# A change to a kernel

A Trainium2 kernel in raw Bass. Each change is traced through the code before it is run; then its result is given, and at the end why.

## The inputs

From the reference program:

~~~python
kernel_name = 'mk_flamingo_gated_d1_seqx_r8_45d129'
~~~

The reference program's inputs, by name, type and shape:

~~~text
x: float32 [2, 256, 256]
ctx_512: float32 [2, 512, 64]
g_xattn: float32 [1]
g_ffn: float32 [1]
L0_xattn_Wq: float32 [2048, 256]
L0_xattn_w_kc_q: float32 [16, 128, 192]
L0_xattn_w_kc_kv: float32 [16, 128, 64]
L0_xattn_W_qr: float32 [16, 192, 64]
L0_xattn_W_kr: float32 [16, 64, 64]
L0_xattn_Wo: float32 [256, 2048]
L0_ffn_gate_w: float32 [64, 256]
L0_ffn_gu_w: float32 [64, 128, 256]
L0_ffn_dp_w: float32 [64, 256, 64]
L0_ffn_sh_gate_w: float32 [64, 256]
L0_ffn_sh_up_w: float32 [64, 256]
L0_ffn_sh_down_w: float32 [256, 64]
L0_ffn_sh_gate1_w: float32 [1, 256]
~~~

## The kernel

This version passes the check below. Parts that the changes do not touch are left out, as marked.

~~~python
from contextlib import ExitStack
import concourse.bass as bass
from concourse import mybir
from concourse.alu_op_type import AluOpType as ALU
F32 = mybir.dt.float32
F32R = mybir.dt.float32r
ACT = mybir.ActivationFunctionType
AX = mybir.AxisListType.X
P = 128
B, S, DIM = 2, 256, 256
L, DC = 512, 64
H, HK, CQ, R = 16, 128, 192, 64
E, EI, TOPK = 64, 64, 8
LN_EPS = 1e-5
TOK = B * S
NT = TOK // P
NC = DIM // P
NS = S // P
NL = L // P
HP = H // 2
QH = CQ // 2
TILES = B * 2 * NS
EP = E // 2
NP = EP + 1
# ... lines 25 to 27 left out
GU = NC * 2 * P
FW = GU + DIM
RING = 4
CI, CC, CS, CZ = 0, P, P + NL * DC, P + 2 * NL * DC
CONSTS = CZ + E
def gated_cross_attention_moe(nc, x, ctx, consts, gains, w_fold_r, w_fold_a, w_fold_b, gate_w, shared_gate1, w_experts, out):
    with ExitStack() as stack:
        def sb(name, shape, dt=F32):
            return stack.enter_context(nc.sbuf_tensor(name, shape, dt))
        def sem(name):
            return stack.enter_context(nc.semaphore(name))
        bank = [stack.enter_context(nc.psum_tensor(f"bank{i}", [P, 512], F32)) for i in range(8)]
        x_sb = sb("x_sb", [P, NT, DIM])
        ctx_sb = sb("ctx_sb", [P, B, NL, DC])
        con = sb("con", [P, CONSTS])
        gain_raw = sb("gain_raw", [P, 2])
        gain = sb("gain", [P, 2])
        eps = sb("eps", [P, 1])
        gate_raw = sb("gate_raw", [P, NC, E])
        gate_hl = sb("gate_hl", [P, NC, 2, E], F32R)
        g1_raw = sb("g1_raw", [P, NC, P])
        g1_hi = sb("g1_hi", [P, NC, P], F32R)
        g1_lo = sb("g1_lo", [P, NC, P], F32R)
        stats = sb("stats", [P, NT, 6])
        meanvar = sb("meanvar", [P, NT, 2])
        stdev = sb("stdev", [P, NT])
        rstd = sb("rstd", [P, NT])
        normed = sb("normed", [P, NT, DIM])
        nT_hi = sb("nT_hi", [P, NC, TOK], F32R)
        nT_lo = sb("nT_lo", [P, NC, TOK], F32R)
# ... lines 58 to 69 left out
        Bout = sb("Bout", [P, HP, DIM])
        Q = [sb(f"Q{h}", [P, TOK], F32R) for h in range(2)]
# ... lines 72 to 75 left out
        probT = [[sb(f"probT{b}{h}", [P, NL, S]) for h in range(2)] for b in range(B)]
        ctxT = sb("ctxT", [P, HP, TOK])
        x1 = sb("x1", [P, NT, DIM])
        logit = sb("logit", [P, NT, E])
        top8 = sb("top8", [P, NT, TOPK])
        cut = sb("cut", [P, NT, E])
        shifted = sb("shifted", [P, NT, E])
# ... lines 83 to 89 left out
        ffn_raw = [sb(f"ffn_raw{i}", [P, FW]) for i in range(RING)]
        ffn_hi = [sb(f"ffn_hi{i}", [P, FW], F32R) for i in range(RING)]
        ffn_lo = [sb(f"ffn_lo{i}", [P, FW], F32R) for i in range(RING)]
        pick = [sb(f"pick{i}", [P, P], F32R) for i in range(RING)]
        act_g = [sb(f"act_g{i}", [P, TOK]) for i in range(2)]
        shared_g = sb("shared_g", [P, TOK])
        gu = [sb(f"gu{i}", [P, TOK]) for i in range(2)]
        weighted = [sb(f"weighted{i}", [P, TOK]) for i in range(2)]
        in_hi = [sb(f"in_hi{i}", [P, TOK], F32R) for i in range(2)]
# ... lines 99 to 102 left out
        cos = con[:, CC:CC + NL * DC].rearrange("p (l d) -> p l d", l=NL)
        sin = con[:, CS:CS + NL * DC].rearrange("p (l d) -> p l d", l=NL)
        stacked = con[:, CZ:CZ + E]
        names = """ctx_loaded con_loaded raw_r_loaded raw_a_loaded raw_b_loaded small_loaded out_stored
            eps_set stat1 mv1 sd1 rstd1 norm1 xT1 xhi1 xlo1
            rope_part rope_done rope_twin kT_made k_hi k_lo
            rT_made rT_copied F_made F_copied A_made A_hi_made A_lo_made B_made B_copied
            q_made q_hi q_lo scored max_made exp_made inv_made normalised transposed probT_copied
            attended ctx_copied gain_made gain_done
            out_made x1_made stat2 mv2 sd2 rstd2 norm2 xT2 xhi2 xlo2
            gate_hi gate_lo g1_split g1_rest logits_made logits_copied top_made cut_made shift_made chosen_made expl_made
            picked_made sum_made pinv_made route_made routeT_made routeT_hi routeT_lo
            w_hi w_lo pick_made gate_mm up_mm weight_mm silu_made shared_g_made gu_made weighted_made in_hi_made
            in_ready down_mm outT_copied outT_t fin_made""".split()
        s = {n: sem(n) for n in names}
        x_loaded = [sem(f"x_loaded{b}") for b in range(B)]
        ffn_loaded = [sem(f"ffn_loaded{i}") for i in range(RING)]
# ... lines 120 to 124 left out
        def tile_of(i):
            return i // (2 * NS), i // NS % 2, i % NS
        def dyn(ap3, t):
            return ap3[:, bass.ds(t, 1), :].rearrange("p a n -> p (a n)")
        @block.sync
        def _(sp):
            def load_r(t):
                sp.dma_start(raw_r[:, :], dyn(wr_r, t)).then_inc(s["raw_r_loaded"], 16)
            def load_a(t):
                sp.dma_start(raw_a[:, :], dyn(wa_r, t)).then_inc(s["raw_a_loaded"], 16)
            def load_b(t):
                sp.dma_start(raw_b[:, :], dyn(wb_r, t)).then_inc(s["raw_b_loaded"], 16)
# ... lines 137 to 169 left out
            def split_lo(slot, q):
                pool.wait_ge(s["w_hi"], q + 1)
                nc.gpsimd.tensor_tensor(ffn_lo[slot][:, :], ffn_raw[slot][:, :], ffn_hi[slot][:, :].bitcast(F32),
                                        ALU.subtract).then_inc(s["w_lo"], 1)
# ... lines 174 to 201 left out
        def _(act):
            def copy(dst, src, done):
                nc.scalar.activation(dst, src, ACT.Copy).then_inc(s[done], 1)
            for b in range(B):
                rows = slice(b * NS, (b + 1) * NS)
                act.wait_ge(s["mv1"], (b + 1) * NS)
                nc.scalar.activation(stdev[:, rows], meanvar[:, rows, 1], ACT.Sqrt,
                                     bias=eps[:, 0:1]).then_inc(s["sd1"], 1)
            def fold_hi(t):
                act.wait_ge(s["A_made"], t + 1)
                copy(A_hi[:, :, :], bank[6][:, 0:NC * P].rearrange("p (c n) -> p c n", c=NC), "A_hi_made")
            def split_nT_hi(tt, b, made, done):
                act.wait_ge(s[made], tt + 1)
                copy(nT_hi[:, :, tt * P:(tt + 1) * P], bank[b][:, 0:NC * P].rearrange("p (c n) -> p c n", c=NC), done)
            def K_split_hi(b):
                act.wait_ge(s["kT_made"], b + 1)
                copy(K_hi[:, b, :], bank[2 * b][:, :], "k_hi")
            def q_hi(t, h):
                act.wait_ge(s["q_made"], t + 1)
                copy(Q[h][0:DC, :], bank[5][DC * h:DC * h + DC, :], "q_hi")
            fold_hi(0)
            for tt in range(NT):
                split_nT_hi(tt, 1 + tt, "xT1", "xhi1")
            K_split_hi(0)
            act.preload_act_table(ACT.Exp)
            act.wait_ge(s["small_loaded"], 48)
            copy(gate_hl[:, :, 0, :], gate_raw[:, :, :], "gate_hi")
            copy(g1_hi[:, :, :], g1_raw[:, :, :], "g1_split")
            nc.scalar.activation(gain[:, :], gain_raw[:, :], ACT.Tanh).then_inc(s["gain_done"], 1)
            q_hi(0, 0)
            def exponentials(t, i):
                act.wait_ge(s["max_made"], t * TILES + i + 1)
                nc.scalar.activation(prob[i % 4][:, :], bank[i % 2][:, :], ACT.Exp, bias=nmax[:, i:i + 1],
                                     accum_out=rsum[:, i:i + 1]).then_inc(s["exp_made"], 1)
            def copy_probT(t, i):
                b, h, sc = tile_of(i)
                act.wait_ge(s["transposed"], t * TILES + i + 1)
                copy(probT[b][h][:, :, sc * P:(sc + 1) * P], bank[2 + i % 2][:, :].rearrange("p (l n) -> p l n", l=NL),
                     "probT_copied")
            def copy_ctx(t, b):
                act.wait_ge(s["attended"], t * B + b + 1)
                copy(dyn(ctxT[:, :, b * S:(b + 1) * S], t), bank[4][:, 0:S], "ctx_copied")
            def pair(t, first, last):
                for i in range(TILES):
                    if i == 0:
                        q_hi(t, 1)
                    if i == 1 and first:
                        K_split_hi(1)
                    if i == 6 and not last:
                        q_hi(t + 1, 0)
                    exponentials(t, i)
                    if i >= 2:
                        copy_probT(t, i - 2)
                    elif not first:
                        copy_probT(t - 1, TILES + i - 2)
                    if not first and i in (1, 5):
                        copy_ctx(t - 1, i // 4)
                    if not last:
                        if i == 3:
                            fold_hi(t + 1)
            pair(0, True, False)
            with act.Fori(1, HP - 1) as t:
                pair(t, False, False)
            pair(HP - 1, False, True)
            copy_probT(HP - 1, TILES - 2)
            copy_probT(HP - 1, TILES - 1)
            copy_ctx(HP - 1, 0)
            copy_ctx(HP - 1, 1)
            def weights_hi(slot, q):
                act.wait_ge(ffn_loaded[slot], (q // RING) * 16 + 16)
                copy(ffn_hi[slot][:, :], ffn_raw[slot][:, :], "w_hi")
            weights_hi(0, 0)
            weights_hi(1, 1)
            for tt in range(NT):
                act.wait_ge(s["mv2"], tt + 1)
                nc.scalar.activation(stdev[:, tt:tt + 1], meanvar[:, tt, 1:2], ACT.Sqrt,
                                     bias=eps[:, 0:1]).then_inc(s["sd2"], 1)
                if tt:
                    split_nT_hi(tt - 1, 4 + (tt - 1) % 2, "xT2", "xhi2")
            act.preload_act_table(ACT.Exp)
            split_nT_hi(NT - 1, 4 + (NT - 1) % 2, "xT2", "xhi2")
            act.wait_ge(s["shift_made"], 1)
            nc.scalar.activation(expl[:, :, :], shifted[:, :, :], ACT.Exp).then_inc(s["expl_made"], 1)
            act.wait_ge(s["weight_mm"], 1)
            nc.scalar.activation(shared_g[:, :], bank[4][:, :], ACT.Sigmoid).then_inc(s["shared_g_made"], 1)
            act.preload_act_table(ACT.Silu)
            def silu(j, q, first=False):
                act.wait_ge(s["gate_mm"], q + 1)
                if not first:
                    act.wait_ge(s["gu_made"], q - 1)
                nc.scalar.activation(act_g[j % 2][:, :], bank[j % 2][:, :], ACT.Silu).then_inc(s["silu_made"], 1)
            def make_pick(slot, q):
                src = stacked[:, bass.ds((q - 1) * 2, 2)]
                nc.scalar.activation(pick[slot][:, :].rearrange("p (e n) -> p e n", e=2),
                                     src.unsqueeze(2).to_broadcast([P, 2, EI]), ACT.Copy).then_inc(s["pick_made"], 1)
            def ffn_pair(j, q):
                silu(j, q)
            silu(0, 0, first=True)
            act.wait_ge(s["routeT_made"], 1)
            copy(routeT[0:E, :], bank[5][0:E, :], "routeT_hi")
            make_pick(1, 1)
            make_pick(2, 2)
            weights_hi(2, 2)
            def step(j, q, ahead=True):
                silu(j, q)
                if ahead:
                    act.wait_ge(s["down_mm"], q - 1)
                    slot = (j + 2) % RING
                    act.wait_ge(ffn_loaded[slot], ((j + 2) // RING) * 16 + (q - j) * (16 // RING) + 16)
                    copy(ffn_hi[slot][:, :], ffn_raw[slot][:, :], "w_hi")
                    make_pick(slot, q + 2)
            silu(1, 1, first=True)
            act.wait_ge(ffn_loaded[3], 16)
            copy(ffn_hi[3][:, :], ffn_raw[3][:, :], "w_hi")
            make_pick(3, 3)
            for j in range(2, RING):
                step(j, j)
            step(RING, RING)
            with act.Fori(1, (NP - 1) // RING - 1) as u:
                for j in range(1, RING + 1):
                    step(j, u * RING + j)
            for q in range(NP - RING, NP):
                step((q - 1) % RING + 1 if False else q, q, ahead=q + 2 < NP)
            for c in range(NC):
                act.wait_ge(s["down_mm"], NP)
                if c == 0:
                    copy(outT[:, c, :], bank[6 + c][:, :], "outT_copied")
        @block.vector
        def _(dve):
            v = nc.vector
            def hold(name, n):
                dve.wait_ge(s[name], n)
            v.memset(eps[:, :], LN_EPS).then_inc(s["eps_set"], 1)
            def copy_rT(t):
                hold("rT_made", t + 1)
                v.tensor_copy(rT[:, :], bank[6][:, 0:HK]).then_inc(s["rT_copied"], 1)
            def copy_F(t):
                hold("F_made", t + 1)
                v.tensor_copy(foldF[:, 0, :], bank[6][:, 0:DC]).then_inc(s["F_copied"], 1)
                v.tensor_copy(foldF[:, 1, :], bank[7][:, 0:DC]).then_inc(s["F_copied"], 1)
            def copy_B(t):
                hold("B_made", t + 1)
                v.tensor_copy(dyn(Bout, t), bank[7][:, DIM:2 * DIM]).then_inc(s["B_copied"], 1)
            def fold_lo(t):
                hold("A_hi_made", t + 1)
                v.tensor_tensor(A_lo[:, :, :], bank[6][:, 0:NC * P].rearrange("p (c n) -> p c n", c=NC),
                                A_hi[:, :, :].bitcast(F32), ALU.subtract).then_inc(s["A_lo_made"], 1)
            def q_lo(t, h):
                hold("q_hi", 2 * t + h + 1)
                v.tensor_tensor(Q[h][DC:P, :], bank[5][DC * h:DC * h + DC, :], Q[h][0:DC, :].bitcast(F32),
                                ALU.subtract).then_inc(s["q_lo"], 1)
            def split_nT_lo(tt, b, hi, done):
                hold(hi, tt + 1)
                v.tensor_tensor(nT_lo[:, :, tt * P:(tt + 1) * P],
                                bank[b][:, 0:NC * P].rearrange("p (c n) -> p c n", c=NC),
                                nT_hi[:, :, tt * P:(tt + 1) * P].bitcast(F32), ALU.subtract).then_inc(s[done], 1)
            def K_split_lo(b):
                hold("k_hi", b + 1)
                v.tensor_tensor(K_lo[:, b, :], bank[2 * b][:, :], K_hi[:, b, :].bitcast(F32),
                                ALU.subtract).then_inc(s["k_lo"], 1)
            def variances(b):
                dve.wait_ge(x_loaded[b], 16)
                for tt in range(b * NS, (b + 1) * NS):
                    v.bn_stats(stats[:, tt, :], x_sb[:, tt, :]).then_inc(s["stat1"], 1)
                for tt in range(b * NS, (b + 1) * NS):
                    hold("stat1", tt + 1)
                    v.bn_aggr(meanvar[:, tt, :], stats[:, tt, :]).then_inc(s["mv1"], 1)
            def normed_rows(b):
                rows = slice(b * NS, (b + 1) * NS)
                hold("sd1", b + 1)
                v.reciprocal(rstd[:, rows], stdev[:, rows]).then_inc(s["rstd1"], 1)
                hold("rstd1", b + 1)
                for tt in range(b * NS, (b + 1) * NS):
                    v.tensor_scalar(normed[:, tt, :], x_sb[:, tt, :], meanvar[:, tt, 0:1], rstd[:, tt:tt + 1],
                                    ALU.subtract, ALU.mult).then_inc(s["norm1"], 1)
            copy_rT(0)
            variances(0)
            copy_F(0)
            variances(1)
            normed_rows(0)
            normed_rows(1)
            fold_lo(0)
            for tt in range(2):
                split_nT_lo(tt, 1 + tt, "xhi1", "xlo1")
            hold("rope_part", 3)
            v.tensor_tensor(kv[:, 0:NL, 1, :], turned[:, 0:NL, :], rot[:, 0:NL, :], ALU.add).then_inc(s["rope_twin"], 1)
            for tt in range(2, NT):
                split_nT_lo(tt, 1 + tt, "xhi1", "xlo1")
# ... lines 390 to 392 left out
            def row_max(t, i):
                hold("scored", t * TILES + i + 1)
                v.tensor_reduce(nmax[:, i:i + 1], bank[i % 2][:, :], AX, ALU.max, negate=True).then_inc(s["max_made"], 1)
            def invert(t, i):
                hold("exp_made", t * TILES + i + 1)
                v.reciprocal(rinv[:, i:i + 1], rsum[:, i:i + 1]).then_inc(s["inv_made"], 1)
            def normalise(t, i):
                hold("inv_made", t * TILES + i + 1)
                v.tensor_scalar(prob[i % 4][:, :], prob[i % 4][:, :], rinv[:, i:i + 1], None,
                                ALU.mult).then_inc(s["normalised"], 1)
            def pair(t, first, last):
                for i in range(TILES):
                    row_max(t, i)
                    if i:
                        normalise(t, i - 1)
                    else:
                        if not first:
                            normalise(t - 1, TILES - 1)
                        q_lo(t, 1)
                    if first and i == 1:
                        K_split_lo(1)
                    if not last:
                        if i == 0:
                            copy_rT(t + 1)
                        if i == 1:
                            copy_F(t + 1)
                        if i == 2:
                            copy_B(t + 1)
                        if i == 3:
                            fold_lo(t + 1)
                        if i == 6:
                            q_lo(t + 1, 0)
                    invert(t, i)
# ... lines 426 to 428 left out
            pair(HP - 1, False, True)
            normalise(HP - 1, TILES - 1)
            hold("gain_done", 1)
            for tt in range(NT):
                hold("out_made", tt + 1)
                v.scalar_tensor_tensor(out=x1[:, tt, :], in0=bank[tt % 2][:, 0:DIM], scalar=gain[:, 0:1],
                                       in1=x_sb[:, tt, :], op0=ALU.mult, op1=ALU.add).then_inc(s["x1_made"], 1)
                hold("x1_made", tt + 1)
                v.bn_stats(stats[:, tt, :], x1[:, tt, :]).then_inc(s["stat2"], 1)
                hold("stat2", tt + 1)
                v.bn_aggr(meanvar[:, tt, :], stats[:, tt, :]).then_inc(s["mv2"], 1)
                hold("sd2", tt + 1)
                v.reciprocal(rstd[:, tt:tt + 1], stdev[:, tt:tt + 1]).then_inc(s["rstd2"], 1)
                hold("rstd2", tt + 1)
                v.tensor_scalar(normed[:, tt, :], x1[:, tt, :], meanvar[:, tt, 0:1], rstd[:, tt:tt + 1],
                                ALU.subtract, ALU.mult).then_inc(s["norm2"], 1)
                if tt:
                    split_nT_lo(tt - 1, 4 + (tt - 1) % 2, "xhi2", "xlo2")
            split_nT_lo(NT - 1, 4 + (NT - 1) % 2, "xhi2", "xlo2")
            hold("logits_made", 1)
            v.tensor_copy(logit[:, :, :], bank[2][:, 0:NT * E].rearrange("p (t e) -> p t e", t=NT))\
                .then_inc(s["logits_copied"], 1)
            hold("logits_copied", 1)
            for tt in range(NT):
                v.max(top8[:, tt, :], logit[:, tt, :]).then_inc(s["top_made"], 1)
            hold("top_made", NT)
            v.tensor_tensor(shifted[:, :, :], logit[:, :, :], top8[:, :, 0:1].to_broadcast([P, NT, E]),
                            ALU.subtract).then_inc(s["shift_made"], 1)
            for tt in range(NT):
                v.match_replace(cut[:, tt, :], top8[:, tt, :], logit[:, tt, :], -3.0e38).then_inc(s["cut_made"], 1)
            hold("cut_made", NT)
            v.tensor_tensor(chosen[:, :, :], cut[:, :, :], logit[:, :, :], ALU.not_equal).then_inc(s["chosen_made"], 1)
            hold("chosen_made", 1)
            hold("expl_made", 1)
            v.tensor_tensor(picked[:, :, :], expl[:, :, :], chosen[:, :, :], ALU.mult).then_inc(s["picked_made"], 1)
            hold("picked_made", 1)
            v.tensor_reduce(psumw[:, :], picked[:, :, :], AX, ALU.add).then_inc(s["sum_made"], 1)
            hold("sum_made", 1)
            v.reciprocal(pinv[:, :], psumw[:, :]).then_inc(s["pinv_made"], 1)
            hold("pinv_made", 1)
            v.tensor_tensor(route[:, :, :], picked[:, :, :], pinv[:, :].unsqueeze(2).to_broadcast([P, NT, E]),
                            ALU.mult).then_inc(s["route_made"], 1)
            def inner(j, q, first=False, weight=None):
                hold("silu_made", q + 1)
                hold("up_mm", q + 1)
                v.tensor_tensor(gu[j % 2][:, :], act_g[j % 2][:, :], bank[2 + j % 2][:, :],
                                ALU.mult).then_inc(s["gu_made"], 1)
                if weight is None:
                    hold("weight_mm", q + 1)
                hold("gu_made", q + 1)
                v.tensor_tensor(weighted[j % 2][:, :], gu[j % 2][:, :],
                                bank[4 + j % 2][:, :] if weight is None else weight, ALU.mult)\
                    .then_inc(s["weighted_made"], 1)
                if not first:
                    hold("down_mm", q - 1)
                hold("weighted_made", q + 1)
                v.tensor_copy(in_hi[j % 2][:, :], weighted[j % 2][:, :]).then_inc(s["in_hi_made"], 1)
                hold("in_hi_made", q + 1)
                v.tensor_tensor(in_lo[j % 2][:, :], weighted[j % 2][:, :], in_hi[j % 2][:, :].bitcast(F32),
                                ALU.subtract).then_inc(s["in_ready"], 1)
            hold("shared_g_made", 1)
            inner(0, 0, first=True, weight=shared_g[:, :])
            hold("routeT_hi", 1)
            v.tensor_tensor(routeT[E:2 * E, :], bank[5][0:E, :], routeT[0:E, :].bitcast(F32),
                            ALU.subtract).then_inc(s["routeT_lo"], 1)
            inner(1, 1, first=True)
            for q in range(2, RING + 1):
# ... lines 496 to 501 left out
            for tt in range(NT):
                hold("outT_t", tt + 1)
                v.scalar_tensor_tensor(out=fin[:, tt, :], in0=bank[tt][:, 0:DIM], scalar=gain[:, 1:2],
                                       in1=x1[:, tt, :], op0=ALU.mult, op1=ALU.add).then_inc(s["fin_made"], 1)
        @block.tensor
        def _(pe):
            mm = nc.tensor.matmul
            def hold(name, n):
                pe.wait_ge(s[name], n)
# ... lines 511 to 544 left out
            def queries(t, which):
                if which == 0:
                    hold("A_hi_made", t + 1)
                    hold("A_lo_made", t + 1)
                for n in range(3 * which, 3 * which + 3):
                    w, y, c = parts[n]
                    last = mm(bank[5][:, :], w[:, c, :], y[:, c, :], start=(n == 0), stop=(n == 5))
                if which:
                    last.then_inc(s["q_made"], 1)
            def transpose_normed(tt, b, norm, done):
                hold(norm, tt + 1)
                for c in range(NC):
                    last = nc.tensor.transpose(bank[b][:, c * P:(c + 1) * P], normed[:, tt, c * P:(c + 1) * P], ident)
                last.then_inc(s[done], 1)
# ... lines 559 to 586 left out
            def transposes(t, i, free=True):
                if free:
                    hold("probT_copied", t * TILES + i - 1)
                hold("normalised", t * TILES + i + 1)
                for c in range(NL):
                    last = nc.tensor.transpose(bank[2 + i % 2][:, c * P:(c + 1) * P], prob[i % 4][:, c * P:(c + 1) * P],
                                               ident)
                last.then_inc(s["transposed"], 1)
            def attend(t, b, chunks, free=True):
                if chunks[0] == 0:
                    hold("probT_copied", t * TILES + (b + 1) * 2 * NS)
                    if free:
                        hold("ctx_copied", t * B + b)
                for c in chunks:
                    for h in range(2):
                        last = mm(bank[4][DC * h:DC * h + DC, 0:S], kv[:, b * NL + c, 0, :], probT[b][h][:, c, :],
                                  start=(c == 0), stop=(c == NL - 1))
                if chunks[-1] == NL - 1:
                    last.then_inc(s["attended"], 1)
            first_half, second_half = range(NL // 2), range(NL // 2, NL)
            def pair(t, first, last):
                for i in range(TILES):
                    if not first or i >= 2:
                        hold("exp_made", t * TILES + i - 1)
                    scores(t, i)
                    if not last and i == 0:
                        fold_r(t + 1)
                    if first and i == 2:
                        hold("k_lo", B)
                    if i >= 2:
                        transposes(t, i - 2, free=not first or i >= 4)
                    elif not first:
                        transposes(t - 1, TILES + i - 2)
                    if not last:
                        if i == 1:
                            fold_b(t + 1)
                            fold_f(t + 1)
                        if i == 2:
                            fold_a(t + 1)
                        if i == 5:
                            queries(t + 1, 0)
                            queries(t + 1, 1)
                    if not first and i in (3, 4):
                        attend(t - 1, 1, (first_half, second_half)[i - 3])
                    if i >= 6:
                        attend(t, 0, (first_half, second_half)[i - 6], free=not first)
            pair(0, True, False)
            with pe.Fori(1, HP - 1) as t:
                pair(t, False, False)
            pair(HP - 1, False, True)
            transposes(HP - 1, TILES - 2)
            transposes(HP - 1, TILES - 1)
            hold("B_copied", HP)
            for tt in range(NT):
                if tt == 1:
                    attend(HP - 1, 1, range(NL))
                hold("ctx_copied", (HP - 1) * B + tt // NS + 1)
                if tt >= 2:
                    hold("x1_made", tt - 1)
                for p in range(HP):
                    last = mm(bank[tt % 2][:, 0:DIM], ctxT[:, p, tt * P:(tt + 1) * P], Bout[:, p, :],
                              start=(p == 0), stop=(p == HP - 1))
                last.then_inc(s["out_made"], 1)
                if tt:
                    if tt >= 3:
                        hold("xlo2", tt - 2)
                    transpose_normed(tt - 1, 4 + (tt - 1) % 2, "norm2", "xT2")
            hold("xlo2", NT - 2)
            transpose_normed(NT - 1, 4 + (NT - 1) % 2, "norm2", "xT2")
            hold("xlo2", NT)
            hold("gate_lo", 1)
            for tt in range(NT):
                rows = slice(tt * P, (tt + 1) * P)
                n = 0
                for c in range(NC):
                    for y, g in ((nT_hi, 0), (nT_hi, 1), (nT_lo, 0)):
                        last = mm(bank[2][:, tt * E:(tt + 1) * E], y[:, c, rows], gate_hl[:, c, g, :],
                                  start=(n == 0), stop=(n == 3 * NC - 1))
                        n += 1
            last.then_inc(s["logits_made"], 1)
            def three_parts(dst, hi, lo, done):
                n = 0
                for c in range(NC):
                    for w, y in ((hi(c), nT_hi), (hi(c), nT_lo), (lo(c), nT_hi)):
                        last = mm(dst, w, y[:, c, :], start=(n == 0), stop=(n == 3 * NC - 1))
                        n += 1
                last.then_inc(s[done], 1)
            def gate_up(j, q, free=True):
                slot = j % RING
                hold("w_lo", q + 1)
                for k, (b, done, used) in enumerate(((j % 2, "gate_mm", "silu_made"), (2 + j % 2, "up_mm", "gu_made"))):
                    if free:
                        hold(used, q - 1)
                    three_parts(bank[b][:, :],
                                lambda c: ffn_hi[slot][:, (2 * c + k) * P:(2 * c + k + 1) * P],
                                lambda c: ffn_lo[slot][:, (2 * c + k) * P:(2 * c + k + 1) * P], done)
            def weight(j, q, free=True):
                hold("pick_made", q)
                if free:
                    hold("weighted_made", q - 1)
                mm(bank[4 + j % 2][:, :], pick[j % RING][:, :], routeT[:, :], start=True,
                   stop=True).then_inc(s["weight_mm"], 1)
            def down(j, q, first=False, last_pair=False):
                hold("in_ready", q + 1)
                slot = j % RING
                for c in range(NC):
                    rows = slice(GU + c * P, GU + (c + 1) * P)
                    for n, (w, y) in enumerate(((ffn_hi, in_hi), (ffn_hi, in_lo), (ffn_lo, in_hi))):
                        last = mm(bank[6 + c][:, :], w[slot][:, rows], y[j % 2][:, :], start=(first and n == 0),
                                  stop=(last_pair and n == 2), skip_group_check=True)
                last.then_inc(s["down_mm"], 1)
            hold("logits_copied", 1)
            hold("g1_rest", 1)
            three_parts(bank[4][:, :], lambda c: g1_hi[:, c, :], lambda c: g1_lo[:, c, :], "weight_mm")
            gate_up(0, 0, free=False)
            for tt in range(NT):
                hold("route_made", 1)
                last = nc.tensor.transpose(bank[5][0:E, tt * P:(tt + 1) * P], route[:, tt, :], ident)
            last.then_inc(s["routeT_made"], 1)
            gate_up(1, 1, free=False)
            hold("routeT_lo", 1)
            weight(1, 1, free=False)
            down(0, 0, first=True)
            for q in range(2, RING + 1):
                gate_up(q, q)
                weight(q, q)
                down(q - 1, q - 1)
# ... lines 714 to 725 left out
def kernel(x, ctx_512, g_xattn, g_ffn, L0_xattn_Wq, L0_xattn_w_kc_q, L0_xattn_w_kc_kv, L0_xattn_W_qr, L0_xattn_W_kr,
# ... lines 727 to 741 left out
    rows = lambda a: a.reshape(NL, P, DC).transpose(1, 0, 2).reshape(P, NL * DC)
# ... lines 743 to 767 left out
    for name, a in arrays.items():
        a = np.ascontiguousarray(a)
        ins[f"in_{name}"] = a
        args.append(nc.dram_tensor(f"in_{name}", a.shape, mybir.dt.from_np(a.dtype), kind="ExternalInput").ap())
    out = nc.dram_tensor("result", (TOK, DIM), F32, kind="ExternalOutput").ap()
# ... lines 773 to 776 left out
~~~

## The check

Each version is built for the chip and then run in the instruction-level simulator with its race detector on. The run must end, and the outputs must be finite and agree with the reference within bounds. A version can fail by a data race, a semaphore race, a deadlock, NaN or inf, wrong values, a read of memory that it has not written, or a refusal by the build. The simulator fills memory that was never written with NaN and refuses most reads of bytes that still belong to an earlier tile. The race detector takes semaphore waits and drains, with what follows from them, as order. Queue order serves between TensorE's matmuls and transposes, except in the row-tile case below; on another engine it does not order a compute instruction's write after an earlier compute instruction's read, whatever the distance. It also counts as data races, when nothing orders them, two engines on one PSUM bank and 32-partition quadrant, reads included; two matmuls from different row tiles of one tiling mode into one bank and quadrant; and two Pool instructions in which different Q7 cores both read or both write the same 16 partitions, the cores being counted from each operand's start partition. A wait on an engine's compute instruction covers its earlier compute instructions. Most reads of SBUF or PSUM bytes last written under another tensor's name are refused, padding included.

## Change 1, to the kernel above

~~~diff
--- before.py
+++ after.py
@@ -76,6 +76,7 @@
         probT = [[sb(f"probT{b}{h}", [P, NL, S]) for h in range(2)] for b in range(B)]
         ctxT = sb("ctxT", [P, HP, TOK])
         x1 = sb("x1", [P, NT, DIM])
+        logitT = sb("logitT", [P, TOK])
         logit = sb("logit", [P, NT, E])
         top8 = sb("top8", [P, NT, TOPK])
         cut = sb("cut", [P, NT, E])
@@ -92,6 +93,8 @@
         ffn_lo = [sb(f"ffn_lo{i}", [P, FW], F32R) for i in range(RING)]
         pick = [sb(f"pick{i}", [P, P], F32R) for i in range(RING)]
         act_g = [sb(f"act_g{i}", [P, TOK]) for i in range(2)]
+        shared_e = sb("shared_e", [P, TOK])
+        shared_d = sb("shared_d", [P, TOK])
         shared_g = sb("shared_g", [P, TOK])
         gu = [sb(f"gu{i}", [P, TOK]) for i in range(2)]
         weighted = [sb(f"weighted{i}", [P, TOK]) for i in range(2)]
@@ -103,6 +106,7 @@
         cos = con[:, CC:CC + NL * DC].rearrange("p (l d) -> p l d", l=NL)
         sin = con[:, CS:CS + NL * DC].rearrange("p (l d) -> p l d", l=NL)
         stacked = con[:, CZ:CZ + E]
+        out_bank, t_bank = (5, 6, 7, 5), (0, 1, 6, 7)
         names = """ctx_loaded con_loaded raw_r_loaded raw_a_loaded raw_b_loaded small_loaded out_stored
             eps_set stat1 mv1 sd1 rstd1 norm1 xT1 xhi1 xlo1
             rope_part rope_done rope_twin kT_made k_hi k_lo
@@ -110,7 +114,7 @@
             q_made q_hi q_lo scored max_made exp_made inv_made normalised transposed probT_copied
             attended ctx_copied gain_made gain_done
             out_made x1_made stat2 mv2 sd2 rstd2 norm2 xT2 xhi2 xlo2
-            gate_hi gate_lo g1_split g1_rest logits_made logits_copied top_made cut_made shift_made chosen_made expl_made
+            gate_hi gate_lo g1_split g1_rest logitT_made logitT_copied z_made shared_e_made shared_d_made logits_made logits_copied top_made cut_made shift_made chosen_made expl_made
             picked_made sum_made pinv_made route_made routeT_made routeT_hi routeT_lo
             w_hi w_lo pick_made gate_mm up_mm weight_mm silu_made shared_g_made gu_made weighted_made in_hi_made
             in_ready down_mm outT_copied outT_t fin_made""".split()
@@ -224,10 +228,6 @@
                 split_nT_hi(tt, 1 + tt, "xT1", "xhi1")
             K_split_hi(0)
             act.preload_act_table(ACT.Exp)
-            act.wait_ge(s["small_loaded"], 48)
-            copy(gate_hl[:, :, 0, :], gate_raw[:, :, :], "gate_hi")
-            copy(g1_hi[:, :, :], g1_raw[:, :, :], "g1_split")
-            nc.scalar.activation(gain[:, :], gain_raw[:, :], ACT.Tanh).then_inc(s["gain_done"], 1)
             q_hi(0, 0)
             def exponentials(t, i):
                 act.wait_ge(s["max_made"], t * TILES + i + 1)
@@ -241,12 +241,28 @@
             def copy_ctx(t, b):
                 act.wait_ge(s["attended"], t * B + b + 1)
                 copy(dyn(ctxT[:, :, b * S:(b + 1) * S], t), bank[4][:, 0:S], "ctx_copied")
+            def first_weights_hi(q):
+                act.wait_ge(ffn_loaded[q], 16)
+                copy(ffn_hi[q][:, :], ffn_raw[q][:, :], "w_hi")
+            def make_pick(slot, q):
+                src = stacked[:, bass.ds((q - 1) * 2, 2)]
+                nc.scalar.activation(pick[slot][:, :].rearrange("p (e n) -> p e n", e=2),
+                                     src.unsqueeze(2).to_broadcast([P, 2, EI]), ACT.Copy).then_inc(s["pick_made"], 1)
             def pair(t, first, last):
                 for i in range(TILES):
                     if i == 0:
                         q_hi(t, 1)
-                    if i == 1 and first:
+                    if first and i == 1:
                         K_split_hi(1)
+                    if first and i == 3:
+                        act.wait_ge(s["small_loaded"], 48)
+                        copy(gate_hl[:, :, 0, :], gate_raw[:, :, :], "gate_hi")
+                        copy(g1_hi[:, :, :], g1_raw[:, :, :], "g1_split")
+                        nc.scalar.activation(gain[:, :], gain_raw[:, :], ACT.Tanh).then_inc(s["gain_done"], 1)
+                    if last and i in (2, 4, 6):
+                        first_weights_hi(i // 2 - 1)
+                    if last and i in (3, 5):
+                        make_pick(i // 2, i // 2)
                     if i == 6 and not last:
                         q_hi(t + 1, 0)
                     exponentials(t, i)
@@ -263,45 +279,38 @@
             with act.Fori(1, HP - 1) as t:
                 pair(t, False, False)
             pair(HP - 1, False, True)
+            copy_ctx(HP - 1, 0)
             copy_probT(HP - 1, TILES - 2)
             copy_probT(HP - 1, TILES - 1)
-            copy_ctx(HP - 1, 0)
-            copy_ctx(HP - 1, 1)
-            def weights_hi(slot, q):
-                act.wait_ge(ffn_loaded[slot], (q // RING) * 16 + 16)
-                copy(ffn_hi[slot][:, :], ffn_raw[slot][:, :], "w_hi")
-            weights_hi(0, 0)
-            weights_hi(1, 1)
-            for tt in range(NT):
-                act.wait_ge(s["mv2"], tt + 1)
-                nc.scalar.activation(stdev[:, tt:tt + 1], meanvar[:, tt, 1:2], ACT.Sqrt,
+            act.preload_act_table(ACT.Sqrt)
+            for b in range(B):
+                rows = slice(b * NS, (b + 1) * NS)
+                act.wait_ge(s["mv2"], (b + 1) * NS)
+                nc.scalar.activation(stdev[:, rows], meanvar[:, rows, 1], ACT.Sqrt,
                                      bias=eps[:, 0:1]).then_inc(s["sd2"], 1)
-                if tt:
-                    split_nT_hi(tt - 1, 4 + (tt - 1) % 2, "xT2", "xhi2")
+                for tt in range(b * NS, (b + 1) * NS):
+                    split_nT_hi(tt, t_bank[tt], "xT2", "xhi2")
+                if b == 0:
+                    copy_ctx(HP - 1, 1)
+                    first_weights_hi(3)
+            for b in range(B):
+                cols = slice(b * S, (b + 1) * S)
+                act.wait_ge(s["logitT_made"], b + 1)
+                copy(logitT[:, cols], bank[4][:, cols], "logitT_copied")
             act.preload_act_table(ACT.Exp)
-            split_nT_hi(NT - 1, 4 + (NT - 1) % 2, "xT2", "xhi2")
             act.wait_ge(s["shift_made"], 1)
             nc.scalar.activation(expl[:, :, :], shifted[:, :, :], ACT.Exp).then_inc(s["expl_made"], 1)
-            act.wait_ge(s["weight_mm"], 1)
-            nc.scalar.activation(shared_g[:, :], bank[4][:, :], ACT.Sigmoid).then_inc(s["shared_g_made"], 1)
+            act.wait_ge(s["z_made"], 1)
+            nc.scalar.activation(shared_e[:, :], bank[4][:, :], ACT.Exp, scale=-1.0).then_inc(s["shared_e_made"], 1)
             act.preload_act_table(ACT.Silu)
             def silu(j, q, first=False):
                 act.wait_ge(s["gate_mm"], q + 1)
                 if not first:
                     act.wait_ge(s["gu_made"], q - 1)
                 nc.scalar.activation(act_g[j % 2][:, :], bank[j % 2][:, :], ACT.Silu).then_inc(s["silu_made"], 1)
-            def make_pick(slot, q):
-                src = stacked[:, bass.ds((q - 1) * 2, 2)]
-                nc.scalar.activation(pick[slot][:, :].rearrange("p (e n) -> p e n", e=2),
-                                     src.unsqueeze(2).to_broadcast([P, 2, EI]), ACT.Copy).then_inc(s["pick_made"], 1)
-            def ffn_pair(j, q):
-                silu(j, q)
             silu(0, 0, first=True)
             act.wait_ge(s["routeT_made"], 1)
             copy(routeT[0:E, :], bank[5][0:E, :], "routeT_hi")
-            make_pick(1, 1)
-            make_pick(2, 2)
-            weights_hi(2, 2)
             def step(j, q, ahead=True):
                 silu(j, q)
                 if ahead:
@@ -311,8 +320,6 @@
                     copy(ffn_hi[slot][:, :], ffn_raw[slot][:, :], "w_hi")
                     make_pick(slot, q + 2)
             silu(1, 1, first=True)
-            act.wait_ge(ffn_loaded[3], 16)
-            copy(ffn_hi[3][:, :], ffn_raw[3][:, :], "w_hi")
             make_pick(3, 3)
             for j in range(2, RING):
                 step(j, j)
@@ -321,7 +328,7 @@
                 for j in range(1, RING + 1):
                     step(j, u * RING + j)
             for q in range(NP - RING, NP):
-                step((q - 1) % RING + 1 if False else q, q, ahead=q + 2 < NP)
+                step(q, q, ahead=q + 2 < NP)
             for c in range(NC):
                 act.wait_ge(s["down_mm"], NP)
                 if c == 0:
@@ -359,27 +366,29 @@
                 hold("k_hi", b + 1)
                 v.tensor_tensor(K_lo[:, b, :], bank[2 * b][:, :], K_hi[:, b, :].bitcast(F32),
                                 ALU.subtract).then_inc(s["k_lo"], 1)
-            def variances(b):
-                dve.wait_ge(x_loaded[b], 16)
+            def variances(src, b, k):
+                tiles = range(b * NS, (b + 1) * NS)
+                for tt in tiles:
+                    v.bn_stats(stats[:, tt, :], src[:, tt, :]).then_inc(s[f"stat{k}"], 1)
+                for tt in tiles:
+                    hold(f"stat{k}", tt + 1)
+                    v.bn_aggr(meanvar[:, tt, :], stats[:, tt, :]).then_inc(s[f"mv{k}"], 1)
+            def normed_rows(src, b, k):
+                rows = slice(b * NS, (b + 1) * NS)
+                hold(f"sd{k}", b + 1)
+                v.reciprocal(rstd[:, rows], stdev[:, rows]).then_inc(s[f"rstd{k}"], 1)
+                hold(f"rstd{k}", b + 1)
                 for tt in range(b * NS, (b + 1) * NS):
-                    v.bn_stats(stats[:, tt, :], x_sb[:, tt, :]).then_inc(s["stat1"], 1)
-                for tt in range(b * NS, (b + 1) * NS):
-                    hold("stat1", tt + 1)
-                    v.bn_aggr(meanvar[:, tt, :], stats[:, tt, :]).then_inc(s["mv1"], 1)
-            def normed_rows(b):
-                rows = slice(b * NS, (b + 1) * NS)
-                hold("sd1", b + 1)
-                v.reciprocal(rstd[:, rows], stdev[:, rows]).then_inc(s["rstd1"], 1)
-                hold("rstd1", b + 1)
-                for tt in range(b * NS, (b + 1) * NS):
-                    v.tensor_scalar(normed[:, tt, :], x_sb[:, tt, :], meanvar[:, tt, 0:1], rstd[:, tt:tt + 1],
-                                    ALU.subtract, ALU.mult).then_inc(s["norm1"], 1)
+                    v.tensor_scalar(normed[:, tt, :], src[:, tt, :], meanvar[:, tt, 0:1], rstd[:, tt:tt + 1],
+                                    ALU.subtract, ALU.mult).then_inc(s[f"norm{k}"], 1)
             copy_rT(0)
-            variances(0)
+            dve.wait_ge(x_loaded[0], 16)
+            variances(x_sb, 0, 1)
             copy_F(0)
-            variances(1)
-            normed_rows(0)
-            normed_rows(1)
+            dve.wait_ge(x_loaded[1], 16)
+            variances(x_sb, 1, 1)
+            normed_rows(x_sb, 0, 1)
+            normed_rows(x_sb, 1, 1)
             fold_lo(0)
             for tt in range(2):
                 split_nT_lo(tt, 1 + tt, "xhi1", "xlo1")
@@ -429,24 +438,18 @@
             pair(HP - 1, False, True)
             normalise(HP - 1, TILES - 1)
             hold("gain_done", 1)
-            for tt in range(NT):
-                hold("out_made", tt + 1)
-                v.scalar_tensor_tensor(out=x1[:, tt, :], in0=bank[tt % 2][:, 0:DIM], scalar=gain[:, 0:1],
-                                       in1=x_sb[:, tt, :], op0=ALU.mult, op1=ALU.add).then_inc(s["x1_made"], 1)
-                hold("x1_made", tt + 1)
-                v.bn_stats(stats[:, tt, :], x1[:, tt, :]).then_inc(s["stat2"], 1)
-                hold("stat2", tt + 1)
-                v.bn_aggr(meanvar[:, tt, :], stats[:, tt, :]).then_inc(s["mv2"], 1)
-                hold("sd2", tt + 1)
-                v.reciprocal(rstd[:, tt:tt + 1], stdev[:, tt:tt + 1]).then_inc(s["rstd2"], 1)
-                hold("rstd2", tt + 1)
-                v.tensor_scalar(normed[:, tt, :], x1[:, tt, :], meanvar[:, tt, 0:1], rstd[:, tt:tt + 1],
-                                ALU.subtract, ALU.mult).then_inc(s["norm2"], 1)
-                if tt:
-                    split_nT_lo(tt - 1, 4 + (tt - 1) % 2, "xhi2", "xlo2")
-            split_nT_lo(NT - 1, 4 + (NT - 1) % 2, "xhi2", "xlo2")
+            for b in range(B):
+                for tt in range(b * NS, (b + 1) * NS):
+                    hold("out_made", tt + 1)
+                    v.scalar_tensor_tensor(out=x1[:, tt, :], in0=bank[out_bank[tt]][:, 0:DIM], scalar=gain[:, 0:1],
+                                           in1=x_sb[:, tt, :], op0=ALU.mult, op1=ALU.add).then_inc(s["x1_made"], 1)
+                hold("x1_made", (b + 1) * NS)
+                variances(x1, b, 2)
+                normed_rows(x1, b, 2)
+                for tt in range(b * NS, (b + 1) * NS):
+                    split_nT_lo(tt, t_bank[tt], "xhi2", "xlo2")
             hold("logits_made", 1)
-            v.tensor_copy(logit[:, :, :], bank[2][:, 0:NT * E].rearrange("p (t e) -> p t e", t=NT))\
+            v.tensor_copy(logit[:, :, :], bank[5][:, 0:NT * E].rearrange("p (t e) -> p t e", t=NT))\
                 .then_inc(s["logits_copied"], 1)
             hold("logits_copied", 1)
             for tt in range(NT):
@@ -474,7 +477,7 @@
                 v.tensor_tensor(gu[j % 2][:, :], act_g[j % 2][:, :], bank[2 + j % 2][:, :],
                                 ALU.mult).then_inc(s["gu_made"], 1)
                 if weight is None:
-                    hold("weight_mm", q + 1)
+                    hold("weight_mm", q)
                 hold("gu_made", q + 1)
                 v.tensor_tensor(weighted[j % 2][:, :], gu[j % 2][:, :],
                                 bank[4 + j % 2][:, :] if weight is None else weight, ALU.mult)\
@@ -486,6 +489,10 @@
                 hold("in_hi_made", q + 1)
                 v.tensor_tensor(in_lo[j % 2][:, :], weighted[j % 2][:, :], in_hi[j % 2][:, :].bitcast(F32),
                                 ALU.subtract).then_inc(s["in_ready"], 1)
+            hold("shared_e_made", 1)
+            v.tensor_scalar(shared_d[:, :], shared_e[:, :], 1.0, None, ALU.add).then_inc(s["shared_d_made"], 1)
+            hold("shared_d_made", 1)
+            v.reciprocal(shared_g[:, :], shared_d[:, :]).then_inc(s["shared_g_made"], 1)
             hold("shared_g_made", 1)
             inner(0, 0, first=True, weight=shared_g[:, :])
             hold("routeT_hi", 1)
@@ -604,6 +611,18 @@
                 if chunks[-1] == NL - 1:
                     last.then_inc(s["attended"], 1)
             first_half, second_half = range(NL // 2), range(NL // 2, NL)
+            def project(tt, pairs):
+                hold("B_copied", pairs[-1] + 1)
+                hold("ctx_copied", pairs[-1] * B + tt // NS + 1)
+                if tt == 3:
+                    hold("x1_made", 1)
+                if tt == 0:
+                    hold("q_lo", 2 * HP)
+                for p in pairs:
+                    last = mm(bank[out_bank[tt]][:, 0:DIM], ctxT[:, p, tt * P:(tt + 1) * P], Bout[:, p, :],
+                              start=(p == 0), stop=(p == HP - 1))
+                if p == HP - 1:
+                    last.then_inc(s["out_made"], 1)
             def pair(t, first, last):
                 for i in range(TILES):
                     if not first or i >= 2:
@@ -628,58 +647,54 @@
                             queries(t + 1, 1)
                     if not first and i in (3, 4):
                         attend(t - 1, 1, (first_half, second_half)[i - 3])
+                    if last and i in (1, 2, 5):
+                        project(0, {1: (0, 1), 2: (2, 3), 5: (4, 5, 6)}[i])
                     if i >= 6:
                         attend(t, 0, (first_half, second_half)[i - 6], free=not first)
             pair(0, True, False)
             with pe.Fori(1, HP - 1) as t:
                 pair(t, False, False)
             pair(HP - 1, False, True)
+            project(1, (0, 1, 2))
             transposes(HP - 1, TILES - 2)
+            project(1, (3, 4, 5, 6))
             transposes(HP - 1, TILES - 1)
-            hold("B_copied", HP)
-            for tt in range(NT):
-                if tt == 1:
-                    attend(HP - 1, 1, range(NL))
-                hold("ctx_copied", (HP - 1) * B + tt // NS + 1)
-                if tt >= 2:
-                    hold("x1_made", tt - 1)
-                for p in range(HP):
-                    last = mm(bank[tt % 2][:, 0:DIM], ctxT[:, p, tt * P:(tt + 1) * P], Bout[:, p, :],
-                              start=(p == 0), stop=(p == HP - 1))
-                last.then_inc(s["out_made"], 1)
-                if tt:
-                    if tt >= 3:
-                        hold("xlo2", tt - 2)
-                    transpose_normed(tt - 1, 4 + (tt - 1) % 2, "norm2", "xT2")
-            hold("xlo2", NT - 2)
-            transpose_normed(NT - 1, 4 + (NT - 1) % 2, "norm2", "xT2")
-            hold("xlo2", NT)
-            hold("gate_lo", 1)
-            for tt in range(NT):
-                rows = slice(tt * P, (tt + 1) * P)
-                n = 0
-                for c in range(NC):
-                    for y, g in ((nT_hi, 0), (nT_hi, 1), (nT_lo, 0)):
-                        last = mm(bank[2][:, tt * E:(tt + 1) * E], y[:, c, rows], gate_hl[:, c, g, :],
-                                  start=(n == 0), stop=(n == 3 * NC - 1))
-                        n += 1
-            last.then_inc(s["logits_made"], 1)
-            def three_parts(dst, hi, lo, done):
+            project(0, (HP - 1,))
+            project(1, (HP - 1,))
+            project(2, range(HP - 1))
+            for tt in range(NS):
+                transpose_normed(tt, t_bank[tt], "norm2", "xT2")
+            attend(HP - 1, 1, range(NL))
+            project(3, range(HP - 1))
+            project(2, (HP - 1,))
+            project(3, (HP - 1,))
+            def parts_of(dst, hi, lo, b=None):
+                cols = slice(0, TOK) if b is None else slice(b * S, (b + 1) * S)
                 n = 0
                 for c in range(NC):
                     for w, y in ((hi(c), nT_hi), (hi(c), nT_lo), (lo(c), nT_hi)):
-                        last = mm(dst, w, y[:, c, :], start=(n == 0), stop=(n == 3 * NC - 1))
+                        last = mm(dst[:, cols], w, y[:, c, cols], start=(n == 0), stop=(n == 3 * NC - 1))
                         n += 1
-                last.then_inc(s[done], 1)
-            def gate_up(j, q, free=True):
+                return last
+            def logits_transposed(b):
+                cols = slice(b * S, (b + 1) * S)
+                n = 0
+                for c in range(NC):
+                    for y in (nT_hi, nT_lo):
+                        last = mm(bank[4][:, cols], gate_hl[:, c, :, :].rearrange("p a e -> p (a e)"), y[:, c, cols],
+                                  start=(n == 0), stop=(n == 2 * NC - 1))
+                        n += 1
+                last.then_inc(s["logitT_made"], 1)
+            def gate_or_up(j, q, k, b=None):
                 slot = j % RING
+                return parts_of(bank[2 * k + j % 2],
+                                lambda c: ffn_hi[slot][:, (2 * c + k) * P:(2 * c + k + 1) * P],
+                                lambda c: ffn_lo[slot][:, (2 * c + k) * P:(2 * c + k + 1) * P], b)
+            def gate_up(j, q):
                 hold("w_lo", q + 1)
-                for k, (b, done, used) in enumerate(((j % 2, "gate_mm", "silu_made"), (2 + j % 2, "up_mm", "gu_made"))):
-                    if free:
-                        hold(used, q - 1)
-                    three_parts(bank[b][:, :],
-                                lambda c: ffn_hi[slot][:, (2 * c + k) * P:(2 * c + k + 1) * P],
-                                lambda c: ffn_lo[slot][:, (2 * c + k) * P:(2 * c + k + 1) * P], done)
+                for k, (made, used) in enumerate((("gate_mm", "silu_made"), ("up_mm", "gu_made"))):
+                    hold(used, q - 1)
+                    gate_or_up(j, q, k).then_inc(s[made], 1)
             def weight(j, q, free=True):
                 hold("pick_made", q)
                 if free:
@@ -695,19 +710,39 @@
                         last = mm(bank[6 + c][:, :], w[slot][:, rows], y[j % 2][:, :], start=(first and n == 0),
                                   stop=(last_pair and n == 2), skip_group_check=True)
                 last.then_inc(s["down_mm"], 1)
-            hold("logits_copied", 1)
+            hold("gate_lo", 1)
+            hold("ctx_copied", HP * B)
+            hold("xlo2", NS)
+            logits_transposed(0)
+            for q in range(2):
+                hold("w_lo", q + 1)
+                gate_or_up(q, q, 0, 0)
+                gate_or_up(q, q, 1, 0)
+            for tt in range(NS, NT):
+                transpose_normed(tt, t_bank[tt], "norm2", "xT2")
+            hold("xlo2", NT)
+            logits_transposed(1)
+            gate_or_up(0, 0, 0, 1).then_inc(s["gate_mm"], 1)
+            hold("logitT_copied", B)
+            for tt in range(NT):
+                last = mm(bank[5][:, tt * E:(tt + 1) * E], logitT[:, tt * P:(tt + 1) * P], stacked, start=True, stop=True)
+            last.then_inc(s["logits_made"], 1)
+            gate_or_up(0, 0, 1, 1).then_inc(s["up_mm"], 1)
             hold("g1_rest", 1)
-            three_parts(bank[4][:, :], lambda c: g1_hi[:, c, :], lambda c: g1_lo[:, c, :], "weight_mm")
-            gate_up(0, 0, free=False)
+            parts_of(bank[4], lambda c: g1_hi[:, c, :], lambda c: g1_lo[:, c, :]).then_inc(s["z_made"], 1)
+            gate_or_up(1, 1, 0, 1).then_inc(s["gate_mm"], 1)
+            gate_or_up(1, 1, 1, 1).then_inc(s["up_mm"], 1)
             for tt in range(NT):
                 hold("route_made", 1)
                 last = nc.tensor.transpose(bank[5][0:E, tt * P:(tt + 1) * P], route[:, tt, :], ident)
             last.then_inc(s["routeT_made"], 1)
-            gate_up(1, 1, free=False)
+            gate_up(2, 2)
             hold("routeT_lo", 1)
             weight(1, 1, free=False)
             down(0, 0, first=True)
-            for q in range(2, RING + 1):
+            down(1, 1)
+            weight(2, 2, free=False)
+            for q in range(3, RING + 1):
                 gate_up(q, q)
                 weight(q, q)
                 down(q - 1, q - 1)
~~~

### Trace

Constants: NT=4, NC=2, NS=2, B=2, HP=8, TILES=8, RING=4, S=256, E=64, NP=33.

1. The hunks, in order.
- New SBUF tensors `logitT`, `shared_e`, `shared_d` [128,512] fp32, 2 KiB per partition each.
- `out_bank=(5,6,7,5)`, `t_bank=(0,1,6,7)`; five new semaphores.
- ACT: the gate/g1/gain block moves into `pair(0)` at i=3. `first_weights_hi(0..2)` and `make_pick(1),(2)` move into the last pair.
- ACT tail: `copy_ctx(7,0)` goes first; Sqrt runs per batch; `copy_ctx(7,1)` and `first_weights_hi(3)` follow batch 0's `split_nT_hi`; `logitT` is copied from bank 4; Sigmoid becomes Exp(-z).
- ACT: later weight and pick copies are removed; the `step` index is simplified.
- DVE: `variances` and `normed_rows` are parametrised; the second norm runs per batch from `out_bank`; logits come from bank 5; `weight_mm` is held at `q`; `shared_g` becomes 1/(1+e).
- PE: `project` replaces the output loop; new `parts_of`, `logits_transposed`, `gate_or_up`; the FFN prologue is reordered, adding `down(1,1)`, `weight(2,2,free=False)`, and a loop from 3.

2. Where the code is left out: fold_a, fold_b, fold_f, fold_r, scores, the SP and Pool bodies, and the PE and DVE loop tails are not printed. The SBUF total cannot be formed; growth is 6 KiB per partition.

3. Last pair, PE waits in `project(0, ...)`. Can they be met?
- i=1, pairs (0,1): `ctx_copied>=3` and `B_copied>=2` were reached long before. `q_lo>=16` needs DVE `q_lo(7,1)` at i=0, which holds `q_hi>=16`, given by ACT `q_hi(7,1)` at i=0. This wait also frees bank 5 from its last readers.
- i=2, pairs (2,3): `ctx_copied>=7`, met.
- i=5, pairs (4,5,6): `ctx_copied>=13`. `copy_ctx(6,0)` at ACT i=1 is increment 13 and needs `attended>=13`, given by `attend(6,0)` in pair 6.
- `queries` is skipped when `last`, so the open group in bank 5 meets no other `start`.

4. PE tail up to the transposes.
- `project(1,(0,1,2))` writes bank 6. Its last printed reader, `fold_lo(7)`, is covered by `hold("A_lo_made", 8)` in `queries(7,0)`.
- `project(0,(7,))` needs `ctx_copied>=15`. `copy_ctx(6,1)` is 14; `copy_ctx(7,0)` is 15 and needs `attended>=15`, from `attend(7,0)` at i=7. `out_made` reaches 1, then 2.
- `project(2, range(7))` writes bank 7 and holds `ctx_copied>=14` and `B_copied>=7`; `B_copied>=8` was already held by `project(0,(7,))`, which covers `copy_B(7)` reading bank 7.
- `transpose_normed(0,0)` and `(1,1)` hold `norm2>=1,2`. DVE makes x1 tiles 0 and 1, `mv2` reaches 2, ACT Sqrt gives `sd2=1`, `norm2` reaches 2. Banks 0 and 1 were last read by `exponentials`, covered through `normalised>=64` in `transposes(7,7)`.

5. Is there a cycle around `copy_ctx(7,1)`? ACT order: Sqrt(0), `split_nT_hi(0)`, `split_nT_hi(1)`, `copy_ctx(7,1)`. PE order: transposes 0 and 1 (`xT2=2`), then `attend(7,1)`, which holds `probT_copied>=64` and `ctx_copied>=15`, both issued earlier on ACT. `attended=16` releases the copy, and `ctx_copied=16` releases `project(2,(7,))` and `project(3,(7,))`. `project(3,...)` into bank 5 holds `x1_made>=1`, DVE's read of bank 5. No cycle.

6. Batch 0 of the FFN prologue. `logits_transposed(0)` writes `bank[4][:,0:256]` after `ctx_copied>=16` and `xlo2>=2`. `gate_or_up(q,q,k,0)` writes banks 0, 2, 1, 3, columns 0:256; banks 0 and 1 are freed by `xlo2>=2`, banks 2 and 3 by `probT_copied>=64`. `w_lo>=1,2` follows `w_hi` 1 and 2 from the last pair, given the unseen Pool order.

7. Transposes of tiles 2 and 3 into banks 6 and 7 hold `norm2>=3,4`. These DVE instructions come after the x1 reads of bank 6 (tile 1) and bank 7 (tile 2), so the waits cover them.

8. Bank 4 between ACT's first `logitT` copy and `logits_transposed(1)`: are they ordered?
- ACT: after `split_nT_hi(3,7)` (`xhi2=4`) comes `act.wait_ge(s["logitT_made"], 1)`, met since step 6, then `copy(logitT[:, 0:256], bank[4][:, 0:256], "logitT_copied")` over all 128 partitions.
- PE: `hold("xlo2", NT)`, then `mm(bank[4][:, cols], ...)` with cols 256:512, M=128.
- `xlo2=4` comes from DVE `split_nT_lo(3)`, which holds `xhi2>=4`. That covers ACT up to `split_nT_hi(3)` only; the copy is issued after it.
- PE's wait on the copy, `hold("logitT_copied", B)`, stands after `logits_transposed(1)` and `gate_or_up(0,0,0,1)`. ACT's copy waits only for `logitT_made>=1`, so the other direction is missing too.
- The columns are disjoint, but the Trainium skill, "PSUM — Partial Sum Buffer", states that a different address in the same bank and quadrant still collides. The check counts this pair as a data race. ACT reads and PE writes bank 4 in all four quadrants with nothing between them.

9. Remaining bank 4 and 5 uses.
- Logits into bank 5 follow `logitT_copied>=2`; DVE's x1 read of bank 5 (tile 3) is covered by `norm2>=4`. Each matmul has `start=True` on its own 64 columns and none accumulates. `stacked` [128,64] adds the hi and lo rows, if it is the stacked identity its use in `make_pick` suggests.
- `parts_of(bank[4], ...)` follows `logitT_copied>=2`.
- Second halves of the gate/up groups start fresh after the first halves stopped; cleared bits leave the data intact.
- The route transposes into bank 5 hold `route_made`, after DVE's logit copy.
- `weight(2,2,free=False)` writes bank 4 after `down(1,1)` holds `in_ready>=2`, which follows `shared_e_made` on DVE.

10. FFN counts. `weight_mm` no longer counts the shared gate, so `weight(q)` gives q, matching `hold("weight_mm", q)`. `gate_up(2,2)` holds `silu_made>=1` and `gu_made>=1`, from `silu(0,0)` and `inner(0,0)`, neither of which needs later PE work. `pick_made` runs 1, 2, 3 in q order. `down_mm`: `down(0)`, `down(1)`, then `down(2)` at q=3 and `down(3)` at q=4, each once, as before. `down(0,0)` into banks 6 and 7 follows `xlo2>=4`.

11. Values. Exp(-z) could overflow only for z below about -88. On normalised rows that is unlikely.

12. Weighing. Steps 3 to 7, 9 and 10 close with printed waits, and no deadlock appears before the FFN prologue. Step 8 leaves an ACT read and a PE write on bank 4 unordered. The detector judges by waits and not by timing, so it holds on every schedule. Faults in unseen fold or Pool lines, or a build refusal for space, cannot be shown. The version is expected to fail by a data race on bank 4 between the batch-0 `logitT` copy and `logits_transposed(1)`.

Verdict before the run: it fails with a data race (chance of passing: 4 in 100).

### Result

The version failed with a data race.

~~~text
PsumBankConflict: PSUM bank conflict (core 0): PE WRITE(bank4) and the earlier Activation READ(bank4) both use PSUM bank 4, partitions 0-31, and nothing orders them: the earlier instruction is Activation instruction #192 and engine PE is only synchronized with Activation instructions through #191.
Prior Instruction I-428 : ACT Activation wait:S[logitT_made]>=1 out=[dt.float32@logitT_set:[[512, 128], [1, 256]]] in=[dt.float32@bank4_set:[[512, 128], [1, 256]], 0, 1, 0] func=ActivationFunctionType.Copy  update:S[logitT_copied]++1
Current Instruction I-1589 :  PE Matmult wait:S[xlo2]>=4 out=[dt.float32@bank4_set+256:[[512, 128], [1, 256]]] in=[dt.float32r@nT_hi_set+256:[[1024, 128], [1, 256]], dt.float32r@gate_hl_set:[[256, 128], [1, 128]]] start_tensor_calc=True stop_tensor_calc=False tile_size=(128, 128) tile_position=(0, 0) 
~~~

## Trying a fix

Step 8 found this: Activation #192 (I-428) is the batch-0 `logitT` copy, and PE's I-1589 opens `logits_transposed(1)` after only `xlo2>=4`, synchronized through #191. PE must hold `logitT_copied>=1` before that call; waiting there keeps both batch copies and the early half-batch matmuls.

~~~diff
--- before.py
+++ after.py
@@ -722,4 +722,5 @@
                 transpose_normed(tt, t_bank[tt], "norm2", "xT2")
             hold("xlo2", NT)
+            hold("logitT_copied", 1)
             logits_transposed(1)
             gate_or_up(0, 0, 0, 1).then_inc(s["gate_mm"], 1)
~~~

The first copy needs only `logitT_made>=1`, given by `logits_transposed(0)`, so the new wait closes no cycle. The second copy waits for `logitT_made>=2`, after the new wait, so the count cannot be passed by a stray increment. Later uses of bank 4 already follow `logitT_copied>=2`. No space is added. What remains is a second fault hidden by the first, in the left-out SP, Pool or loop-tail lines, or in the values; the printed waits elsewhere close, so passing is likely. Chance of passing: 88 in 100.

The patched version passed the check.

The run confirms the wait; the patched version was not run on a chip. It cures the fault: PE's write now follows the batch-0 read. It gives up the overlap of that copy with `logits_transposed(1)`, which one bank does not allow. `gate_or_up(0, 0, 0, 1)`, which writes bank 0, could stand between `hold("xlo2", NT)` and the new hold; that order was not run. "Likely" in the forecast rested partly on left-out lines.

## Why change 1 failed

The rule comes from the Trainium skill, "PSUM — Partial Sum Buffer": two engines that access one bank and 32-partition quadrant at the same time collide even at disjoint columns. Before the change, all logits matmuls wrote bank 2, and the one reader of those logits, DVE's copy, waited for `logits_made`, raised by the last of them.

A chip is exposed too (not run): both instructions are released soon after `split_nT_hi(3, ...)`, and by that page an overlap raises `PSUM_COLLISION` and mostly gives the reader wrong data.

The trace in hindsight. Step 8 decided it and holds: the pair, the bank, the column halves and the wait all match the message. Steps 4, 6, 9 and 10 rested partly on left-out lines: the fold bodies, the Pool order behind `w_lo`, the contents of `stacked`, and the PE loop tail. The failing version was built and simulated, which settles the space doubt of step 2. The patched version passed, which settles for the check the unseen lines, `stacked`, and the overflow doubt of step 11 on these inputs. The trace named no second fault, and none showed.

To carry over. When a change fills one PSUM bank in column halves with an evacuating copy between them, check that a wait orders that copy and the matmul into the second half, one way or the other, wherever they share a 32-partition quadrant. A wait that reaches the copying engine through another engine covers only the instructions up to the one that raised it.
